# Gated cross-conditioning, top-two routing and a mixture of self-attention experts

A Trainium2 kernel in raw Bass, and a series of changes to it. Each change is traced through the code, then its result is given.

The first phase loops over the batches: it normalises `x`, attends to the windowed context, adds a tanh term to `acc`, and computes router logits, from which the top-two `gates` follow. The second phase runs one unit per expert and batch: projections, a bf16 split of q and k into packed columns, scores, exponentials, values and an output projection added into `acc`. The tensor engine writes eight PSUM tensors, the vector and scalar engines empty them, GpSimd builds the packed columns, and the sync queue moves weights, activations and the rows of maxima. The two shared banks in `psM` follow a static schedule in which `misc_ps` counts writes and `misc_free` counts emptyings. Everything else is ordered by counting semaphores, with `Step` making an engine wait for its own earlier instruction.

## The inputs

The reference program's inputs, by name, type and shape:

~~~text
x: float32 [8, 256, 256]
ctx_1024: float32 [8, 77, 256]
condB_pt: float32 [8]
_lenS2: int32 [8]
L0_xcond_W_a: float32 [256, 256]
L0_xcond_W_c: float32 [256, 512]
L0_ffn_rW1: float32 [128, 256]
L0_ffn_rb1: float32 [128]
L0_ffn_ln_g: float32 [128]
L0_ffn_ln_b: float32 [128]
L0_ffn_rW2: float32 [8, 128]
L0_ffn_rb2: float32 [8]
L0_ffn_qW: float32 [8, 256, 256]
L0_ffn_qb: float32 [8, 256]
L0_ffn_kW: float32 [8, 256, 256]
L0_ffn_kb: float32 [8, 256]
L0_ffn_vW: float32 [8, 256, 256]
L0_ffn_vb: float32 [8, 256]
L0_ffn_oW: float32 [8, 256, 256]
L0_ffn_ob: float32 [8, 256]
~~~

## The kernel

This version passes the check below.

~~~python
from contextlib import ExitStack
import concourse.bass as bass
from concourse import mybir
ALU = mybir.AluOpType
ACT = mybir.ActivationFunctionType
AX = mybir.AxisListType
F32 = mybir.dt.float32
BF16 = mybir.dt.bfloat16
I32 = mybir.dt.int32
class Step:
    def __init__(self, eng, sem):
        self.eng, self.sem, self.done = eng, sem, 0
    def begin(self, turn, per):
        self.turn, self.per, self.local = turn, per, 0
    def __call__(self, ins, apart=None):
        self.local += 1
        ins.then_inc(self.sem, 1)
        self.eng.wait_ge(self.sem, self.turn * self.per + (self.done + self.local))
        if apart:
            apart(self.eng)
    def end(self, turns):
        assert self.local == self.per, self.local
        self.done += turns * self.per
def pixart_block(nc, x, ctx_e, ctx_t, p_t, src_len, waT, wcT, rw1T, rb1, ln_g, ln_b, rw2T, rb2,
                 qwT, qb, kwT, kb, vwT, vb, owT, ob, out):
    B, S, E = x.shape
    L = ctx_e.shape[1]
    NE = qwT.shape[0]
    R = rw1T.shape[1]
    H = 16
    D = E // H
    P = 128
    TT = S // P
    KT = E // P
    NT = B * TT
    G = 4
    NG = H // G
    V1 = D + 1
    KR = 6 * D
    KM = KR + 2
    SCALE = float(D) ** -0.5
    WINDOW, DEV_POW, NEG, EPS = 16.0, 128.0, 1e9, 1e-5
    assert TT == 2 and KT == 2 and NG == 4 and E == H * D and NE % 2 == 0 and R == P
    NJ = NE // 2
    SLOTS = [(0, 0), (1, 0), (0, 1), (1, 1), (0, 2), (2, 0)]
    with ExitStack() as st:
        def sb(name, shape, dt=F32):
            return st.enter_context(nc.sbuf_tensor(name, shape, dt))
        def psum(name):
            return st.enter_context(nc.psum_tensor(name, [P, 512], F32))
        def sem(name):
            return st.enter_context(nc.semaphore(name))
        acc = sb("acc", [P, NT, E])
        xT = sb("xT", [P, B, KT, S])
        gates = sb("gates", [P, NE * NT])
        ident = sb("ident", [P, P])
        ident_bf = sb("ident_bf", [P, P], BF16)
        enc = sb("enc", [L, E])
        encT = sb("encT", [P, KT, B * L])
        wa = sb("wa", [P, KT, E])
        wc = sb("wc", [P, 2 * KT, E])
        waenc = sb("waenc", [P, KT, B * L])
        pt = sb("pt", [P, B])
        len_i = sb("len_i", [P, B], I32)
        len_f = sb("len_f", [P, B])
        w_start = sb("w_start", [P, B])
        w_end = sb("w_end", [P, B])
        idx = sb("idx", [P, L])
        keep = sb("keep", [P, B, L])
        keep2 = sb("keep2", [P, B, L])
        fill = sb("fill", [P, B, L])
        gauss = sb("gauss", [P, B, L])
        rw1 = sb("rw1", [P, KT, R])
        rw2 = sb("rw2", [R, NE])
        rb1_b = sb("rb1_b", [P, R])
        lng_b = sb("lng_b", [P, R])
        lnb_b = sb("lnb_b", [P, R])
        rb2_b = sb("rb2_b", [P, NE])
        obr = sb("obr", [NE, E])
        mhalf = sb("mhalf", [P, TT])
        carry = sb("carry", [P, 16])
        stats = sb("stats", [P, TT, 6])
        mv = sb("mv", [P, TT, 2])
        veps = sb("veps", [P, TT])
        rstd = sb("rstd", [P, TT])
        hn = sb("hn", [P, TT, E])
        hnT = sb("hnT", [P, KT, S])
        sc = sb("sc", [P, TT, L])
        smx = sb("smx", [P, TT])
        ssum = sb("ssum", [P, TT])
        al = sb("al", [P, TT, L])
        alT = sb("alT", [L, S])
        cxT = sb("cxT", [P, KT, S])
        th = sb("th", [P, TT, E])
        rh = sb("rh", [P, TT, R])
        rhT = sb("rhT", [P, S])
        lg = sb("lg", [P, NT, NE])
        rank = sb("rank", [P, NE])
        pr = sb("pr", [P, NT, NE])
        pr2 = sb("pr2", [P, NT, NE])
        eq = sb("eq", [P, NT, NE])
        oh1 = sb("oh1", [P, NT, NE])
        oh2 = sb("oh2", [P, NT, NE])
        r1 = sb("r1", [P, NT])
        r2 = sb("r2", [P, NT])
        r3 = sb("r3", [P, NT])
        gt = sb("gt", [P, NT, NE])
        gT = sb("gT", [NE, NT, P])
        xs = [sb(f"xs{p}", [P, KT, S]) for p in range(2)]
        wqkv = [sb(f"wqkv{p}", [P, 3, KT, E]) for p in range(2)]
        bqkv = [sb(f"bqkv{p}", [P, 3, E]) for p in range(2)]
        wo = [sb(f"wo{p}", [P, KT, E]) for p in range(2)]
        q32 = sb("q32", [P, TT * H, D])
        k32 = sb("k32", [P, TT * H, D])
        res = sb("res", [P, TT * H, D])
        qpack = sb("qpack", [P, TT * H, KR], BF16)
        kpack = sb("kpack", [P, TT * H, KM], BF16)
        Qp = [sb(f"Qp{p}", [KM, H, S], BF16) for p in range(2)]
        Kp = [sb(f"Kp{p}", [KM, H, S], BF16) for p in range(2)]
        vaug = [sb(f"vaug{p}", [P, TT, H, V1]) for p in range(2)]
        negm = [sb(f"negm{p}", [P, TT, G]) for p in range(2)]
        mhl = [sb(f"mhl{p}", [P, TT, 2 * G], BF16) for p in range(2)]
        mT = [sb(f"mT{p}", [2 * G, S], BF16) for p in range(2)]
        NP_ = 4
        pexp = [sb(f"pexp{n}", [P, TT, S]) for n in range(NP_)]
        oun = sb("oun", [P, NG, S])
        rcp = sb("rcp", [P, TT, H])
        rgt = sb("rgt", [P, TT, H])
        onm = sb("onm", [P, TT, H, D])
        onT = sb("onT", [P, KT, S])
        NS = 3
        S_BANK, BACK = (0, 1, 2, 1), (4, 2, 4, 2)
        psS = [psum(f"psS{n}") for n in range(NS)]
        psT = [psum(f"psT{n}") for n in range(2)]
        psV = psum("psV")
        psM = [psum("psA"), psum("psB")]
        x_in, const_in, bc_in, enc_in = sem("x_in"), sem("const_in"), sem("bc_in"), sem("enc_in")
        w_in, wo_in, mrow_in, stored = sem("w_in"), sem("wo_in"), sem("mrow_in"), sem("stored")
        xs_in = [sem(f"xs_in{p}") for p in range(2)]
        ident_made, iota_made, pool_step = sem("ident_made"), sem("iota_made"), sem("pool_step")
        dve_step = sem("dve_step")
        masks_made, gauss_arg, gauss_made = sem("masks_made"), sem("gauss_arg"), sem("gauss_made")
        waenc_ps, waenc_made = sem("waenc_ps"), sem("waenc_made")
        var_made, rstd_made = sem("var_made"), sem("rstd_made")
        hn_made, hnT_ps, hnT_made = sem("hn_made"), sem("hnT_ps"), sem("hnT_made")
        score_ps, smax_made, sexp_made = sem("score_ps"), sem("smax_made"), sem("sexp_made")
        al_made, alT_ps, alT_made = sem("al_made"), sem("alT_ps"), sem("alT_made")
        cx_ps, cx_made, co_ps, tanh_made = sem("cx_ps"), sem("cx_made"), sem("co_ps"), sem("tanh_made")
        rh_ps, rh_made, rhT_ps, rhT_made, lg_ps = (sem("rh_ps"), sem("rh_made"), sem("rhT_ps"),
                                                   sem("rhT_made"), sem("lg_ps"))
        lsub_made, lexp_made, gt_made, gT_ps, gT_made, ob_ps, ob_added = (
            sem("lsub_made"), sem("lexp_made"), sem("gt_made"), sem("gT_ps"), sem("gT_made"),
            sem("ob_ps"), sem("ob_added"))
        xT_kept = sem("xT_kept")
        s_ps, max_made, t_ps, exp_made = sem("s_ps"), sem("max_made"), sem("t_ps"), sem("exp_made")
        pv_ps, oun_made = sem("pv_ps"), sem("oun_made")
        misc_ps = [sem("miscA_ps"), sem("miscB_ps")]
        misc_free = [sem("miscA_free"), sem("miscB_free")]
        mhl_made = sem("mhl_made")
        split_made = sem("split_made")
        ROW = [("v", 0, 0), ("m", 1, 1),
               ("m", 2, 0), ("k", 0, 1), ("q", 0, 0), ("k", 1, 1), ("q", 1, 0),
               ("m", 3, 1), ("k", 2, 0), ("q", 2, 1), ("k", 3, 0), ("q", 3, 1),
               ("m", 0, 0), ("pq", 0, 1), ("pk", 0, 0), ("t1", 0, 1), ("t1", 1, 0), ("t2", 0, 1), ("o", 0, 0)]
        AHEAD = {"pq": 2, "pk": 2, "v": 1, "k": 1, "q": 1}
        BEFORE = ([("pq", 0, -2), ("pk", 0, -2), ("v", 0, -1)]
                  + [(w, g, -1) for g in range(NG) for w in "kq"] + [("pq", 0, -1), ("pk", 0, -1), ("m", 0, -1)])
        bank_of = {(w, g): b for w, g, b in ROW}
        order_of = {(w, g): [e[:2] for e in ROW if e[2] == b].index((w, g)) for w, g, b in ROW}
        per_row = [sum(b == n for _, _, b in ROW) for n in range(2)]
        use_before, used = {}, [0, 0]
        for w, g, row in BEFORE:
            use_before[(w, g, row)] = used[bank_of[(w, g)]]
            used[bank_of[(w, g)]] += 1
        def use(what, g, u):
            row = u - (1 if what == "m" and g == 0 else AHEAD.get(what, 0))
            b = bank_of[(what, g)]
            if isinstance(row, int) and row < 0:
                return b, use_before[(what, g, row)]
            return b, row * per_row[b] + (used[b] + order_of[(what, g)])
        def bank_written(eng, what, g, u):
            b, n = use(what, g, u)
            eng.wait_ge(misc_ps[b], n + 1)
            return psM[b], misc_free[b]
        def open_bank(pe, what, g, u):
            b, n = use(what, g, u)
            if not (isinstance(n, int) and n == 0):
                pe.wait_ge(misc_free[b], n)
            return psM[b], misc_ps[b]
        def emptied(eng, what, g, u):
            b, n = use(what, g, u)
            eng.wait_ge(misc_free[b], n + 1)
        S_AHEAD = [(2, 0), (3, 0), (0, 1), (1, 1)]
        block = st.enter_context(nc.Block())
        carried = [0]
        def apart(eng):
            carried[0] += 1
            c = carried[0] % 8
            if eng.engine == nc.vector.engine:
                eng.memset(carry[:, c:c + 1], 0.0)
            else:
                eng.tensor_tensor(carry[:, 8 + c:9 + c], mhalf[:, 0:1], mhalf[:, 0:1], ALU.mult)
        @block.sync
        def _(sp):
            sp.dma_start(acc[:], x.rearrange("b (t p) e -> p (b t) e", p=P)).then_inc(x_in, 16)
            sp.dma_start(pt[:], p_t.partition_broadcast(P)).then_inc(bc_in, 16)
            sp.dma_start(len_i[:], src_len.partition_broadcast(P)).then_inc(bc_in, 16)
            for dst, src in ((encT, ctx_t.rearrange("(k p) n -> p k n", p=P)),
                             (wa, waT.rearrange("(k p) n -> p k n", p=P)),
                             (wc, wcT.rearrange("(k p) n -> p k n", p=P)),
                             (rw1, rw1T.rearrange("(k p) n -> p k n", p=P)),
                             (rw2, rw2T), (obr, ob),
                             (rb1_b, rb1.partition_broadcast(P)), (lng_b, ln_g.partition_broadcast(P)),
                             (lnb_b, ln_b.partition_broadcast(P)), (rb2_b, rb2.partition_broadcast(P))):
                sp.dma_start(dst[:], src).then_inc(const_in, 16)
            with sp.Fori(0, B) as b:
                sp.wait_ge(x_in, 16)
                sp.wait_ge(cx_ps, b)
                sp.dma_start(enc[:], ctx_e[b]).then_inc(enc_in, 16)
            loads = [0]
            def load_qkv(p, jo):
                e = 2 * jo + p
                for n, (w, bias) in enumerate(((qwT, qb), (kwT, kb), (vwT, vb))):
                    sp.dma_start(wqkv[p][:, n], w[e].rearrange("(k p) o -> p k o", p=P)).then_inc(w_in, 16)
                    sp.dma_start(bqkv[p][:, n], bias[e].partition_broadcast(P)).then_inc(w_in, 16)
                loads[0] += 6 * 16
                sp.wait_ge(w_in, loads[0])
            def load_o(p, jo):
                sp.dma_start(wo[p][:], owT[2 * jo + p].rearrange("(k p) o -> p k o", p=P)).then_inc(wo_in, 16)
            def load_x(p, b):
                sp.dma_start(xs[p][:], xT[:, b]).then_inc(xs_in[p], 16)
            def send_max(p, g, u):
                emptied(sp, "m", g, u)
                n = 4 * u + g
                if not (isinstance(n, int) and n == 0):
                    sp.wait_ge(mrow_in, 16 * n)
                sp.dma_start(Qp[p][KR:KM, G * g:G * g + G, :], mT[g % 2][:]).then_inc(mrow_in, 16)
            for p in range(2):
                load_qkv(p, 0)
                load_o(p, 0)
            sp.wait_ge(wo_in, 32)
            sp.wait_ge(xT_kept, B)
            load_x(0, 0)
            load_x(1, 0)
            send_max(0, 0, 0)
            def row(jo, b, p):
                u = 2 * b + (2 * B * jo + p)
                send_max(p, 1, u)
                last = isinstance(b, int) and b == B - 1
                if last and jo + 1 < NJ:
                    load_qkv(p, jo + 1)
                load_x(p, 0 if last else b + 1)
                send_max(p, 2, u)
                send_max(p, 3, u)
                send_max(1 - p, 0, u + 1)
            for jo in range(NJ):
                for p in range(2):
                    row(jo, 0, p)
                with sp.Fori(1, B - 1) as b:
                    for p in range(2):
                        row(jo, b, p)
                for p in range(2):
                    row(jo, B - 1, p)
                    if jo + 1 < NJ:
                        bank, n = use("o", 0, 2 * B * (jo + 1) - 2 + p)
                        sp.wait_ge(misc_ps[bank], n + 1)
                        load_o(p, jo + 1)
                        if p == 1:
                            sp.wait_ge(wo_in, 32 * (jo + 2))
            emptied(sp, "o", 0, NE * B - 1)
            sp.dma_start(out.rearrange("b (t p) e -> p (b t) e", p=P), acc[:]).then_inc(stored, 16)
            sp.wait_ge(stored, 16)
            for p in range(2):
                sp.wait_ge(xs_in[p], 8 * NE * B + 16)
            sp.wait_ge(mrow_in, 16 * (4 * NE * B + 1))
        @block.gpsimd
        def _(pool):
            own = Step(pool, pool_step)
            own.begin(0, 3)
            own(pool.memset(ident[:], 0.0))
            own(pool.affine_select(out=ident[:], in_=ident[:], compare_op=ALU.not_equal, fill=1.0, base=0,
                                   pattern=[[-1, P]], channel_multiplier=1))
            pool.tensor_copy(ident_bf[:], ident[:]).then_inc(ident_made, 1)
            pool.iota(idx[:], pattern=[[1, L]], base=0, channel_multiplier=0,
                      allow_small_or_imprecise_dtypes=True).then_inc(iota_made, 1)
            pool.iota(rank[:], pattern=[[-1, NE]], base=NE, channel_multiplier=0,
                      allow_small_or_imprecise_dtypes=True).then_inc(iota_made, 1)
            pool.memset(kpack[:, :, KR:KM], 1.0)
            for p in range(2):
                pool.memset(vaug[p][:, :, :, D:V1], 1.0)
            own(pool.memset(mhalf[:], -0.5))
            own.end(1)
            with pool.Fori(0, B) as b:
                for n in range(3):
                    pool.wait_ge(var_made, 3 * b + (n + 1))
                    pool.tensor_tensor(rstd[:], veps[:], mhalf[:], ALU.pow).then_inc(rstd_made, 1)
                    if n == 1:
                        pool.wait_ge(hnT_made, 2 * b + 2)
                        apart(pool)
                        pool.tensor_copy(xT[:, b], hnT[:]).then_inc(xT_kept, 1)
            def slots(pack, which, m):
                at = [n for n, s in enumerate(SLOTS) if s[which] == m]
                if len(at) == 3 and at[1] - at[0] != at[2] - at[1]:
                    groups = [at[:2], at[2:]]
                else:
                    groups = [at]
                for g in groups:
                    step = D * (g[1] - g[0]) if len(g) > 1 else D
                    v = pack[:, :, D * g[0]:D * g[0] + D] if len(g) == 1 else \
                        pack[:, :, D * g[0]:D * g[0] + step * len(g)].rearrange(
                            "p n (c r) -> p n c r", c=len(g))[:, :, :, 0:D] \
                        if D * g[0] + step * len(g) <= pack.shape[2] else None
                    assert v is not None
                    yield v, len(g)
            def split(x32, pack, which, u, n, steps):
                emptied(pool, ("pq", "pk")[n], 0, u)
                apart(pool)
                last = None
                for m in range(3):
                    first = True
                    for v, k in slots(pack, which, m):
                        src = (x32 if m == 0 else res)[:]
                        if m == 2:
                            lead = pack[:, :, lead_col:lead_col + D]
                            last = pool.tensor_tensor(v, res[:], lead, ALU.subtract)
                        else:
                            if k > 1:
                                src = src.unsqueeze(2).to_broadcast([P, TT * H, k, D])
                            last = pool.tensor_copy(v, src)
                            if first:
                                steps(last, apart)
                                first = False
                    if m < 2:
                        lead_col = D * [i for i, s in enumerate(SLOTS) if s[which] == m][0]
                    if m == 0:
                        steps(pool.tensor_tensor(res[:], x32[:], pack[:, :, lead_col:lead_col + D], ALU.subtract),
                              apart)
                last.then_inc(split_made, 1)
            def unit(u, turn):
                own.begin(turn, 6)
                split(q32, qpack, 1, u, 0, own)
                split(k32, kpack, 0, u, 1, own)
            for u in range(2):
                unit(u, 0)
                own.end(1)
            with pool.Fori(0, NE * B) as i:
                unit(i + 2, i)
            own.end(NE * B)
        @block.tensor
        def _(pe):
            pe.wait_ge(ident_made, 1)
            pe.wait_ge(const_in, 16 * 10)
            half = B * L // 2
            for m in range(KT):
                for c in range(2):
                    for k in range(KT):
                        mm = pe.matmul(psS[0][:, 0:half] if (m, c) == (0, 0) else
                                       [psS[1], psS[2], psT[0]][2 * m + c - 1][:, 0:half],
                                       wa[:, k, m * P:m * P + P], encT[:, k, c * half:c * half + half],
                                       start=(k == 0), stop=(k == KT - 1))
                    mm.then_inc(waenc_ps, 1)
            pe.wait_ge(waenc_made, 4)
            with pe.Fori(0, B) as b:
                def turn(ps):
                    for k in range(KT):
                        for t in range(TT):
                            mm = pe.transpose(ps[:, k * S + t * P:k * S + t * P + P],
                                              hn[:, t, k * P:k * P + P], ident[:])
                    mm.then_inc(hnT_ps, 1)
                pe.wait_ge(hn_made, 2 * b + 1)
                turn(psS[0])
                pe.wait_ge(hnT_made, 2 * b + 1)
                for t in range(TT):
                    for k in range(KT):
                        mm = pe.matmul(psS[1][:, t * L:t * L + L], hnT[:, k, t * P:t * P + P],
                                       waenc[:, k, bass.ds(b * L, L)], start=(k == 0), stop=(k == KT - 1))
                mm.then_inc(score_ps, 1)
                pe.wait_ge(al_made, b + 1)
                for t in range(TT):
                    mm = pe.transpose(psS[2][0:L, t * P:t * P + P], al[:, t, :], ident[:])
                mm.then_inc(alT_ps, 1)
                pe.wait_ge(alT_made, b + 1)
                pe.wait_ge(enc_in, 16 * b + 16)
                for k in range(KT):
                    mm = pe.matmul(psT[0][:, k * S:k * S + S], enc[:, k * P:k * P + P], alT[:],
                                   start=True, stop=True)
                mm.then_inc(cx_ps, 1)
                pe.wait_ge(cx_made, b + 1)
                for t in range(TT):
                    for k in range(2 * KT):
                        src = cxT if k < KT else hnT
                        mm = pe.matmul(psT[1][:, t * E:t * E + E], src[:, k % KT, t * P:t * P + P], wc[:, k, :],
                                       start=(k == 0), stop=(k == 2 * KT - 1))
                mm.then_inc(co_ps, 1)
                pe.wait_ge(hn_made, 2 * b + 2)
                turn(psS[0])
                pe.wait_ge(hnT_made, 2 * b + 2)
                for t in range(TT):
                    for k in range(KT):
                        mm = pe.matmul(psS[1][:, t * R:t * R + R], hnT[:, k, t * P:t * P + P], rw1[:, k, :],
                                       start=(k == 0), stop=(k == KT - 1))
                mm.then_inc(rh_ps, 1)
                pe.wait_ge(rh_made, b + 1)
                for t in range(TT):
                    mm = pe.transpose(psS[2][:, t * P:t * P + P], rh[:, t, :], ident[:])
                mm.then_inc(rhT_ps, 1)
                pe.wait_ge(rhT_made, b + 1)
                for t in range(TT):
                    mm = pe.matmul(psV[:, t * NE:t * NE + NE], rhT[:, t * P:t * P + P], rw2[:],
                                   start=True, stop=True)
                mm.then_inc(lg_ps, 1)
            pe.wait_ge(gt_made, 1)
            banks = [psS[0], psS[1], psS[2], psT[0]]
            for t in range(NT):
                mm = pe.transpose(banks[t // 4][0:NE, (t % 4) * P:(t % 4) * P + P], gt[:, t, :], ident[:])
            mm.then_inc(gT_ps, 1)
            pe.wait_ge(gT_made, 1)
            for b in range(B):
                if b > 1:
                    pe.wait_ge(ob_added, b - 1)
                for t in range(TT):
                    mm = pe.matmul(psM[b % 2][:, t * E:t * E + E], gT[:, TT * b + t, :], obr[:],
                                   start=True, stop=True)
                mm.then_inc(ob_ps, 1)
            pe.wait_ge(ob_added, B)
            def project(what, n, p, u):
                ps, written = open_bank(pe, what, 0, u)
                for t in range(TT):
                    for k in range(KT):
                        mm = pe.matmul(ps[:, t * E:t * E + E], xs[p][:, k, t * P:t * P + P], wqkv[p][:, n, k, :],
                                       start=(k == 0), stop=(k == KT - 1))
                mm.then_inc(written, 1)
            def pack(what, g, u):
                src, rows = (kpack, KM) if what == "k" else (qpack, KR)
                pe.wait_ge(split_made, 2 * u + (2 if what == "k" else 1))
                ps, written = open_bank(pe, what, g, u)
                for h in range(G):
                    for t in range(TT):
                        c = h * S + t * P
                        mm = pe.transpose(ps[:].bitcast(BF16)[0:rows, c:c + P], src[:, t * H + G * g + h, :],
                                          ident_bf[:])
                mm.then_inc(written, 1)
            def turn_max(g, u):
                pe.wait_ge(mhl_made, 4 * u + g + 1)
                ps, written = open_bank(pe, "m", g, u)
                for t in range(TT):
                    mm = pe.transpose(ps[:].bitcast(BF16)[0:2 * G, t * P:t * P + P], mhl[g % 2][:, t, :], ident_bf[:])
                mm.then_inc(written, 1)
            def scores(p, g, j, u):
                h = G * g + j
                if j == 0 and g < 2:
                    emptied(pe, "k", g, u)
                    emptied(pe, "q", g, u)
                n = H * u + h
                back = BACK[j]
                if not (isinstance(n, int) and n < back):
                    pe.wait_ge(max_made, n - back + 1)
                for t in range(TT):
                    mm = pe.matmul(psS[S_BANK[j]][:, t * S:t * S + S], Qp[p][0:KR, h, t * P:t * P + P],
                                   Kp[p][0:KR, h, :], start=True, stop=True)
                mm.then_inc(s_ps, 1)
            def scores_T(p, h, u):
                for k in range(TT):
                    mm = pe.matmul(psT[h % 2][:, k * S:k * S + S], Kp[p][0:KM, h, k * P:k * P + P],
                                   Qp[p][0:KM, h, :], start=True, stop=True)
                mm.then_inc(t_ps, 1)
            def values(p, h, u):
                g, j = h // G, h % G
                n = 4 * u + g
                if j == 0 and not (isinstance(n, int) and n == 0):
                    pe.wait_ge(oun_made, n)
                pe.wait_ge(exp_made, 16 * u + h + 1)
                for k in range(TT):
                    mm = pe.matmul(psV[32 * j:32 * j + V1, (g % 2) * S:(g % 2) * S + S],
                                   vaug[p][:, k, h, :], pexp[h % NP_][:, k, :],
                                   start=(k == 0), stop=(k == TT - 1))
                if j == G - 1:
                    mm.then_inc(pv_ps, 1)
            pe.wait_ge(xs_in[0], 16)
            project("pq", 0, 0, 0)
            project("pk", 1, 0, 0)
            project("v", 2, 0, 0)
            for g in range(NG):
                pack("k", g, 0)
                pack("q", g, 0)
            pe.wait_ge(xs_in[1], 16)
            project("pq", 0, 1, 1)
            project("pk", 1, 1, 1)
            for j in range(G):
                scores(0, 0, j, 0)
            turn_max(0, 0)
            for j in range(G):
                scores(0, 1, j, 0)
            def row(u, p):
                for g in range(NG):
                    sg, du = S_AHEAD[g]
                    su, spar = u + du, (p + du) % 2
                    pe.wait_ge(mrow_in, 64 * u + 16 * (g + 1))
                    for j in range(G):
                        scores(spar, sg, j, su)
                        h = G * g + j
                        scores_T(p, h, u)
                        if j > 0:
                            values(p, h - 1, u)
                        if j == 1:
                            mg, md = [(1, 0), (2, 0), (3, 0), (0, 1)][g]
                            turn_max(mg, u + md)
                        if j == 2:
                            if g == 0:
                                project("v", 2, 1 - p, u + 1)
                            elif g == 3:
                                pe.wait_ge(xs_in[p], 8 * (u - p) + 32)
                                project("pq", 0, p, u + 2)
                            else:
                                pack("k", 2 * g - 2, u + 1)
                                pack("q", 2 * g - 2, u + 1)
                    if g == 3:
                        project("pk", 1, p, u + 2)
                    elif g > 0:
                        pack("k", 2 * g - 1, u + 1)
                        pack("q", 2 * g - 1, u + 1)
                    values(p, G * g + G - 1, u)
                pe.wait_ge(oun_made, 4 * u + 4)
                for t in range(TT):
                    ps, written = open_bank(pe, "t1", t, u)
                    for g in range(NG):
                        mm = pe.transpose(ps[:, g * P:g * P + P], oun[:, g, t * P:t * P + P], ident[:])
                    mm.then_inc(written, 1)
                emptied(pe, "t1", 0, u)
                emptied(pe, "t1", 1, u)
                ps, written = open_bank(pe, "t2", 0, u)
                for k in range(KT):
                    for t in range(TT):
                        mm = pe.transpose(ps[:, k * S + t * P:k * S + t * P + P],
                                          onm[:, t, k * H // KT:(k + 1) * H // KT, :].rearrange("p h d -> p (h d)"),
                                          ident[:])
                mm.then_inc(written, 1)
                emptied(pe, "t2", 0, u)
                ps, written = open_bank(pe, "o", 0, u)
                for t in range(TT):
                    for k in range(KT):
                        mm = pe.matmul(ps[:, t * E:t * E + E], onT[:, k, t * P:t * P + P], wo[p][:, k, :],
                                       start=(k == 0), stop=(k == KT - 1))
                mm.then_inc(written, 1)
            with pe.Fori(0, NE * B // 2) as i:
                for p in range(2):
                    row(2 * i + p, p)
        @block.scalar
        def _(act):
            act.wait_ge(gauss_arg, 1)
            act.activation(gauss[:], gauss[:], ACT.Exp, scale=-1.0 / DEV_POW).then_inc(gauss_made, 1)
            half = B * L // 2
            for n in range(4):
                act.wait_ge(waenc_ps, n + 1)
                src = [psS[0], psS[1], psS[2], psT[0]][n]
                act.activation(waenc[:, n // 2, (n % 2) * half:(n % 2) * half + half], src[:, 0:half],
                               ACT.Copy).then_inc(waenc_made, 1)
            with act.Fori(0, B) as b:
                act.wait_ge(hnT_ps, 2 * b + 1)
                act.wait_ge(xT_kept, b)
                act.activation(hnT[:].rearrange("p k s -> p (k s)"), psS[0][:], ACT.Copy).then_inc(hnT_made, 1)
                act.wait_ge(smax_made, b + 1)
                for t in range(TT):
                    ins = act.activation(sc[:, t, :], sc[:, t, :], ACT.Exp, bias=smx[:, t:t + 1],
                                         accum_out=ssum[:, t:t + 1])
                    ins.then_inc(sexp_made, 1)
                act.wait_ge(alT_ps, b + 1)
                act.activation(alT[:], psS[2][0:L, 0:S], ACT.Copy).then_inc(alT_made, 1)
                act.wait_ge(cx_ps, b + 1)
                act.activation(cxT[:].rearrange("p k s -> p (k s)"), psT[0][:], ACT.Copy).then_inc(cx_made, 1)
                act.wait_ge(co_ps, b + 1)
                act.activation(th[:].rearrange("p k s -> p (k s)"), psT[1][:], ACT.Tanh).then_inc(tanh_made, 1)
                act.wait_ge(hnT_ps, 2 * b + 2)
                act.activation(hnT[:].rearrange("p k s -> p (k s)"), psS[0][:], ACT.Copy).then_inc(hnT_made, 1)
                act.wait_ge(rhT_ps, b + 1)
                act.activation(rhT[:], psS[2][:, 0:S], ACT.Copy).then_inc(rhT_made, 1)
            act.wait_ge(lsub_made, 1)
            act.activation(pr[:], lg[:], ACT.Exp).then_inc(lexp_made, 1)
            act.wait_ge(gT_ps, 1)
            for n in range(4):
                last = act.activation(gT[:, 4 * n:4 * n + 4, :].rearrange("p a b -> p (a b)"),
                                      [psS[0], psS[1], psS[2], psT[0]][n][0:NE, :], ACT.Copy)
            last.then_inc(gT_made, 1)
            def keep_q(p, g, u):
                ps, free = bank_written(act, "q", g, u)
                act.activation(Qp[p][0:KR, G * g:G * g + G, :].rearrange("p h s -> p (h s)"),
                               ps[:].bitcast(BF16)[0:KR, :], ACT.Copy).then_inc(free, 1)
            def keep_max(g, u):
                ps, free = bank_written(act, "m", g, u)
                n = 4 * u + g
                if not (isinstance(n, int) and n < 2):
                    act.wait_ge(mrow_in, 16 * (n - 1))
                act.activation(mT[g % 2][:], ps[:].bitcast(BF16)[0:2 * G, 0:S], ACT.Copy).then_inc(free, 1)
            for g in range(NG):
                keep_q(0, g, 0)
            keep_max(0, 0)
            def row(u, p):
                for g in range(NG):
                    for j in range(G):
                        h = G * g + j
                        act.wait_ge(t_ps, 16 * u + h + 1)
                        n = 16 * u + h
                        act.activation(pexp[h % NP_][:].rearrange("p k s -> p (k s)"), psT[h % 2][:],
                                       ACT.Exp, scale=SCALE).then_inc(exp_made, 1)
                        if j == 1:
                            mg, md = [(1, 0), (2, 0), (3, 0), (0, 1)][g]
                            keep_max(mg, u + md)
                        if j == 2 and g in (1, 2):
                            keep_q(1 - p, 2 * g - 2, u + 1)
                    if g in (1, 2):
                        keep_q(1 - p, 2 * g - 1, u + 1)
                    act.wait_ge(pv_ps, 4 * u + g + 1)
                    act.activation(oun[:, g, :], psV[:, (g % 2) * S:(g % 2) * S + S], ACT.Copy).then_inc(oun_made, 1)
                ps, free = bank_written(act, "t2", 0, u)
                act.activation(onT[:].rearrange("p k s -> p (k s)"), ps[:], ACT.Copy).then_inc(free, 1)
            with act.Fori(0, NE * B // 2) as i:
                for p in range(2):
                    row(2 * i + p, p)
        @block.vector
        def _(dve):
            own = Step(dve, dve_step)
            own.begin(0, 8)
            dve.memset(psV[:], 0.0)
            dve.wait_ge(iota_made, 2)
            dve.wait_ge(bc_in, 32)
            own(dve.tensor_scalar(w_start[:], pt[:], -WINDOW, 0.0, ALU.add, ALU.max))
            own(dve.tensor_scalar(w_end[:], pt[:], WINDOW, None, ALU.add))
            own(dve.tensor_copy(len_f[:], len_i[:]))
            own(dve.tensor_tensor(w_end[:], w_end[:], len_f[:], ALU.min))
            idx_b = idx[:].unsqueeze(1).to_broadcast([P, B, L])
            def per_batch(a):
                return a[:].unsqueeze(2).to_broadcast([P, B, L])
            own(dve.tensor_tensor(keep[:], idx_b, per_batch(w_start), ALU.is_ge))
            own(dve.tensor_tensor(keep2[:], idx_b, per_batch(w_end), ALU.is_le))
            own(dve.tensor_tensor(keep[:], keep[:], keep2[:], ALU.mult))
            dve.tensor_scalar(fill[:], keep[:], NEG, -NEG, ALU.mult, ALU.add)
            own(dve.tensor_tensor(gauss[:], idx_b, per_batch(pt), ALU.subtract))
            dve.tensor_tensor(gauss[:], gauss[:], gauss[:], ALU.mult).then_inc(gauss_arg, 1)
            own.end(1)
            dve.wait_ge(gauss_made, 1)
            dve.wait_ge(x_in, 16)
            dve.wait_ge(const_in, 160)
            def stats_of(tiles, n, b):
                for t in range(TT):
                    last = dve.bn_stats(stats[:, t, :], tiles[t])
                own(last, apart)
                for t in range(TT):
                    last = dve.bn_aggr(mv[:, t, :], stats[:, t, :])
                own(last)
                dve.tensor_scalar(veps[:], mv[:, :, 1], EPS, None, ALU.add).then_inc(var_made, 1)
                dve.wait_ge(rstd_made, 3 * b + (n + 1))
            def normalise(dst, tiles):
                for t in range(TT):
                    last = dve.tensor_scalar(dst[:, t, :], tiles[t], mv[:, t, 0:1], rstd[:, t:t + 1],
                                             ALU.subtract, ALU.mult)
                return last
            with dve.Fori(0, B) as b:
                own.begin(b, 16)
                tiles = [acc[:, TT * b + t, :] for t in range(TT)]
                stats_of(tiles, 0, b)
                normalise(hn, tiles).then_inc(hn_made, 1)
                dve.wait_ge(score_ps, b + 1)
                kb_ = keep[:, bass.ds(b, 1), :].to_broadcast([P, TT, L])
                fb_ = fill[:, bass.ds(b, 1), :].to_broadcast([P, TT, L])
                own(dve.tensor_tensor(sc[:], psS[1][:, 0:TT * L].rearrange("p (t l) -> p t l", t=TT), kb_, ALU.mult))
                own(dve.tensor_tensor(sc[:], sc[:], fb_, ALU.add))
                dve.tensor_reduce(smx[:], sc[:], AX.X, ALU.max, negate=True).then_inc(smax_made, 1)
                dve.wait_ge(sexp_made, TT * b + TT)
                own(dve.reciprocal(ssum[:], ssum[:]))
                own(dve.tensor_tensor(sc[:], sc[:], ssum[:].unsqueeze(2).to_broadcast([P, TT, L]), ALU.mult))
                dve.tensor_tensor(al[:], sc[:], gauss[:, bass.ds(b, 1), :].to_broadcast([P, TT, L]),
                                  ALU.mult).then_inc(al_made, 1)
                dve.wait_ge(tanh_made, b + 1)
                own(dve.tensor_tensor(acc[:, bass.ds(TT * b, TT), :], acc[:, bass.ds(TT * b, TT), :], th[:], ALU.add),
                    apart)
                stats_of(tiles, 1, b)
                normalise(hn, tiles).then_inc(hn_made, 1)
                dve.wait_ge(rh_ps, b + 1)
                rtiles = [rh[:, t, :] for t in range(TT)]
                own(dve.tensor_tensor(rh[:], psS[1][:, 0:TT * R].rearrange("p (t r) -> p t r", t=TT),
                                      rb1_b[:].unsqueeze(1).to_broadcast([P, TT, R]), ALU.add))
                stats_of(rtiles, 2, b)
                own(normalise(rh, rtiles))
                own(dve.tensor_tensor(rh[:], rh[:], lng_b[:].unsqueeze(1).to_broadcast([P, TT, R]), ALU.mult))
                own(dve.tensor_tensor(rh[:], rh[:], lnb_b[:].unsqueeze(1).to_broadcast([P, TT, R]), ALU.add))
                dve.tensor_scalar(rh[:], rh[:], 0.0, None, ALU.max).then_inc(rh_made, 1)
                dve.wait_ge(lg_ps, b + 1)
                own(dve.tensor_tensor(lg[:, bass.ds(TT * b, TT), :],
                                      psV[:, 0:TT * NE].rearrange("p (t e) -> p t e", t=TT),
                                      rb2_b[:].unsqueeze(1).to_broadcast([P, TT, NE]), ALU.add))
            own.end(B)
            def per_token(a):
                return a[:].unsqueeze(2).to_broadcast([P, NT, NE])
            rank_b = rank[:].unsqueeze(1).to_broadcast([P, NT, NE])
            own.begin(0, 18)
            own(dve.tensor_reduce(r1[:], lg[:], AX.X, ALU.max))
            dve.tensor_tensor(lg[:], lg[:], per_token(r1), ALU.subtract).then_inc(lsub_made, 1)
            dve.wait_ge(lexp_made, 1)
            own(dve.reduce_sum(r2[:], pr[:], AX.X))
            own(dve.reciprocal(r2[:], r2[:]))
            own(dve.tensor_tensor(pr[:], pr[:], per_token(r2), ALU.mult))
            def pick(src, top, one_hot):
                own(dve.tensor_reduce(top[:], src[:], AX.X, ALU.max))
                own(dve.tensor_tensor(eq[:], src[:], per_token(top), ALU.is_equal))
                own(dve.tensor_tensor(eq[:], eq[:], rank_b, ALU.mult))
                own(dve.tensor_reduce(r3[:], eq[:], AX.X, ALU.max))
                own(dve.tensor_tensor(one_hot[:], eq[:], per_token(r3), ALU.is_equal))
            pick(pr, r1, oh1)
            own(dve.scalar_tensor_tensor(pr2[:].rearrange("p a b -> p (a b)"), oh1[:].rearrange("p a b -> p (a b)"),
                                         -2.0, pr[:].rearrange("p a b -> p (a b)"), ALU.mult, ALU.add))
            pick(pr2, r2, oh2)
            own(dve.tensor_tensor(r1[:], r1[:], r2[:], ALU.add))
            own(dve.reciprocal(r1[:], r1[:]))
            own(dve.tensor_tensor(oh1[:], oh1[:], oh2[:], ALU.add))
            own.end(1)
            own.begin(0, 2)
            own(dve.tensor_tensor(oh1[:], oh1[:], pr[:], ALU.mult))
            dve.tensor_tensor(gt[:], oh1[:], per_token(r1), ALU.mult).then_inc(gt_made, 1)
            dve.wait_ge(gt_made, 1)
            own(dve.tensor_copy(gates[:].rearrange("p (e t) -> p t e", e=NE), gt[:]))
            own.end(1)
            for b in range(B):
                dve.wait_ge(ob_ps, b + 1)
                a = acc[:, TT * b:TT * b + TT, :]
                dve.tensor_tensor(a, a, psM[b % 2][:].rearrange("p (t e) -> p t e", t=TT),
                                  ALU.add).then_inc(ob_added, 1)
            def keep_32(what, n, dst, p, u):
                ps, free = bank_written(dve, what, 0, u)
                if not (isinstance(u, int) and u == 0):
                    dve.wait_ge(split_made, 2 * u)
                dve.tensor_tensor(dst[:].rearrange("p (t h) d -> p t (h d)", t=TT),
                                  ps[:].rearrange("p (t e) -> p t e", t=TT),
                                  bqkv[p][:, n, :].unsqueeze(1).to_broadcast([P, TT, E]),
                                  ALU.add).then_inc(free, 1)
            def keep_v(p, u):
                ps, free = bank_written(dve, "v", 0, u)
                dve.tensor_tensor(vaug[p][:, :, :, 0:D], ps[:].rearrange("p (t h d) -> p t h d", t=TT, h=H),
                                  bqkv[p][:, 2, :].rearrange("p (h d) -> p h d", h=H).unsqueeze(1)
                                  .to_broadcast([P, TT, H, D]), ALU.add).then_inc(free, 1)
            def keep_k(p, g, u):
                ps, free = bank_written(dve, "k", g, u)
                dve.tensor_copy(Kp[p][0:KM, G * g:G * g + G, :].rearrange("p h s -> p (h s)"),
                                ps[:].bitcast(BF16)[0:KM, :]).then_inc(free, 1)
            def head_max(g, j, u):
                dve.wait_ge(s_ps, 16 * u + G * g + j + 1)
                dve.tensor_reduce(negm[g % 2][:, :, j], psS[S_BANK[j]][:].rearrange("p (t s) -> p t s", t=TT), AX.X,
                                  ALU.max, negate=True).then_inc(max_made, 1)
            def split_max(g, u):
                dve.wait_ge(max_made, 16 * u + G * g + G)
                own(dve.tensor_copy(mhl[g % 2][:, :, 0:G], negm[g % 2][:]))
                dve.tensor_tensor(mhl[g % 2][:, :, G:2 * G], negm[g % 2][:], mhl[g % 2][:, :, 0:G],
                                  ALU.subtract).then_inc(mhl_made, 1)
            own.begin(0, 2)
            keep_32("pq", 0, q32, 0, 0)
            keep_32("pk", 1, k32, 0, 0)
            keep_v(0, 0)
            for g in range(NG):
                keep_k(0, g, 0)
            keep_32("pq", 0, q32, 1, 1)
            keep_32("pk", 1, k32, 1, 1)
            for g in range(2):
                for j in range(G):
                    head_max(g, j, 0)
                split_max(g, 0)
            own.end(1)
            def row(u, p, e, tile):
                for g in range(NG):
                    sg, du = S_AHEAD[g]
                    for j in range(G):
                        head_max(sg, j, u + du)
                        if j == 2:
                            if g == 0:
                                keep_v(1 - p, u + 1)
                            elif g == 3:
                                keep_32("pq", 0, q32, p, u + 2)
                            else:
                                keep_k(1 - p, 2 * g - 2, u + 1)
                    split_max(sg, u + du)
                    if g == 3:
                        keep_32("pk", 1, k32, p, u + 2)
                    elif g > 0:
                        keep_k(1 - p, 2 * g - 1, u + 1)
                for t in range(TT):
                    ps, free = bank_written(dve, "t1", t, u)
                    heads = ps[:].rearrange("p (h c) -> p h c", h=H)
                    own(dve.reciprocal(rcp[:, t, :], heads[:, :, D]))
                    own(dve.tensor_scalar(rgt[:, t, :], rcp[:, t, :], gates[:, bass.ds(e * NT + tile + t, 1)], None, ALU.mult))
                    dve.tensor_tensor(onm[:, t], heads[:, :, 0:D],
                                      rgt[:, t, :].unsqueeze(2).to_broadcast([P, H, D]), ALU.mult).then_inc(free, 1)
                ps, free = bank_written(dve, "o", 0, u)
                a = acc[:, bass.ds(tile, TT), :]
                dve.tensor_tensor(a, a, ps[:].rearrange("p (t e) -> p t e", t=TT), ALU.add).then_inc(free, 1)
            with dve.Fori(0, NJ) as jo:
                with dve.Fori(0, B) as b:
                    own.begin(jo * B + b, 2 * (NG + 2 * TT))
                    for p in range(2):
                        row(2 * B * jo + 2 * b + p, p, 2 * jo + p, TT * b)
            own.end(NJ * B)
def kernel(**inputs):
    import numpy as np
    import concourse.bacc as bacc
    from concourse.bass_utils import run_bass_kernel_spmd
    def turned(a):
        return np.ascontiguousarray(np.swapaxes(a, -1, -2))
    i = {k: np.asarray(v) for k, v in inputs.items()}
    f = {n: i["L0_ffn_" + n] for n in ("rW1", "rb1", "ln_g", "ln_b", "rW2", "rb2", "qW", "qb", "kW", "kb",
                                       "vW", "vb", "oW", "ob")}
    ctx = i["ctx_1024"]
    arrays = {
        "x": i["x"], "ctx_e": ctx,
        "ctx_t": np.ascontiguousarray(ctx.transpose(2, 0, 1).reshape(ctx.shape[2], -1)),
        "p_t": i["condB_pt"], "src_len": i["_lenS2"],
        "waT": turned(i["L0_xcond_W_a"]), "wcT": turned(i["L0_xcond_W_c"]),
        "rw1T": turned(f["rW1"]), "rb1": f["rb1"], "ln_g": f["ln_g"], "ln_b": f["ln_b"],
        "rw2T": turned(f["rW2"]), "rb2": f["rb2"],
        "qwT": turned(f["qW"]), "qb": f["qb"], "kwT": turned(f["kW"]), "kb": f["kb"],
        "vwT": turned(f["vW"]), "vb": f["vb"], "owT": turned(f["oW"]), "ob": f["ob"],
    }
    nc = bacc.Bacc("TRN2", target_bir_lowering=False, num_devices=1)
    args = {n: nc.dram_tensor("in_" + n, a.shape, mybir.dt.from_np(a.dtype), kind="ExternalInput").ap()
            for n, a in arrays.items()}
    out = nc.dram_tensor("out_0", i["x"].shape, F32, kind="ExternalOutput").ap()
    pixart_block(nc, out=out, **args)
    r = run_bass_kernel_spmd(nc, [{"in_" + n: np.ascontiguousarray(a) for n, a in arrays.items()}], core_ids=[0])
    return r.results[0]["out_0"]
~~~

## The check

Each version is built for the chip and then run in the instruction-level simulator with its race detector on. The run must end, and the outputs must be finite and agree with the reference within bounds. A version can fail by a data race (a PSUM bank conflict among them), a semaphore race, a deadlock, NaN or inf, wrong values, a read of memory that it has not written, or a refusal by the build. The simulator fills memory that was never written with NaN and refuses most reads of bytes that still belong to an earlier tile.

## Change 1, to the kernel above

~~~diff
--- before.py
+++ after.py
@@ -78,7 +78,6 @@
         rb2_b = sb("rb2_b", [P, NE])
         obr = sb("obr", [NE, E])
         mhalf = sb("mhalf", [P, TT])
-        carry = sb("carry", [P, 16])
         stats = sb("stats", [P, TT, 6])
         mv = sb("mv", [P, TT, 2])
         veps = sb("veps", [P, TT])
@@ -135,8 +134,7 @@
         psV = psum("psV")
         psM = [psum("psA"), psum("psB")]
         x_in, const_in, bc_in, enc_in = sem("x_in"), sem("const_in"), sem("bc_in"), sem("enc_in")
-        w_in, wo_in, mrow_in, stored = sem("w_in"), sem("wo_in"), sem("mrow_in"), sem("stored")
-        xs_in = [sem(f"xs_in{p}") for p in range(2)]
+        w_in, wo_in, xs_in, mrow_in, stored = sem("w_in"), sem("wo_in"), sem("xs_in"), sem("mrow_in"), sem("stored")
         ident_made, iota_made, pool_step = sem("ident_made"), sem("iota_made"), sem("pool_step")
         dve_step = sem("dve_step")
         masks_made, gauss_arg, gauss_made = sem("masks_made"), sem("gauss_arg"), sem("gauss_made")
@@ -192,14 +190,8 @@
             eng.wait_ge(misc_free[b], n + 1)
         S_AHEAD = [(2, 0), (3, 0), (0, 1), (1, 1)]
         block = st.enter_context(nc.Block())
-        carried = [0]
         def apart(eng):
-            carried[0] += 1
-            c = carried[0] % 8
-            if eng.engine == nc.vector.engine:
-                eng.memset(carry[:, c:c + 1], 0.0)
-            else:
-                eng.tensor_tensor(carry[:, 8 + c:9 + c], mhalf[:, 0:1], mhalf[:, 0:1], ALU.mult)
+            eng.nop()
         @block.sync
         def _(sp):
             sp.dma_start(acc[:], x.rearrange("b (t p) e -> p (b t) e", p=P)).then_inc(x_in, 16)
@@ -228,12 +220,9 @@
             def load_o(p, jo):
                 sp.dma_start(wo[p][:], owT[2 * jo + p].rearrange("(k p) o -> p k o", p=P)).then_inc(wo_in, 16)
             def load_x(p, b):
-                sp.dma_start(xs[p][:], xT[:, b]).then_inc(xs_in[p], 16)
+                sp.dma_start(xs[p][:], xT[:, b]).then_inc(xs_in, 16)
             def send_max(p, g, u):
                 emptied(sp, "m", g, u)
-                n = 4 * u + g
-                if not (isinstance(n, int) and n == 0):
-                    sp.wait_ge(mrow_in, 16 * n)
                 sp.dma_start(Qp[p][KR:KM, G * g:G * g + G, :], mT[g % 2][:]).then_inc(mrow_in, 16)
             for p in range(2):
                 load_qkv(p, 0)
@@ -251,6 +240,8 @@
                     load_qkv(p, jo + 1)
                 load_x(p, 0 if last else b + 1)
                 send_max(p, 2, u)
+                if isinstance(b, int) and b == 0 and p == 1 and jo > 0:
+                    sp.wait_ge(wo_in, 32 * (jo + 1))
                 send_max(p, 3, u)
                 send_max(1 - p, 0, u + 1)
             for jo in range(NJ):
@@ -266,12 +257,11 @@
                         sp.wait_ge(misc_ps[bank], n + 1)
                         load_o(p, jo + 1)
                         if p == 1:
-                            sp.wait_ge(wo_in, 32 * (jo + 2))
+                            sp.wait_ge(wo_in, 32 * (jo + 1) + 16)
             emptied(sp, "o", 0, NE * B - 1)
             sp.dma_start(out.rearrange("b (t p) e -> p (b t) e", p=P), acc[:]).then_inc(stored, 16)
             sp.wait_ge(stored, 16)
-            for p in range(2):
-                sp.wait_ge(xs_in[p], 8 * NE * B + 16)
+            sp.wait_ge(xs_in, 16 * (NE * B + 2))
             sp.wait_ge(mrow_in, 16 * (4 * NE * B + 1))
         @block.gpsimd
         def _(pool):
@@ -476,14 +466,14 @@
                                    start=(k == 0), stop=(k == TT - 1))
                 if j == G - 1:
                     mm.then_inc(pv_ps, 1)
-            pe.wait_ge(xs_in[0], 16)
+            pe.wait_ge(xs_in, 16)
             project("pq", 0, 0, 0)
             project("pk", 1, 0, 0)
             project("v", 2, 0, 0)
             for g in range(NG):
                 pack("k", g, 0)
                 pack("q", g, 0)
-            pe.wait_ge(xs_in[1], 16)
+            pe.wait_ge(xs_in, 32)
             project("pq", 0, 1, 1)
             project("pk", 1, 1, 1)
             for j in range(G):
@@ -509,7 +499,7 @@
                             if g == 0:
                                 project("v", 2, 1 - p, u + 1)
                             elif g == 3:
-                                pe.wait_ge(xs_in[p], 8 * (u - p) + 32)
+                                pe.wait_ge(xs_in, 16 * (u + 3))
                                 project("pq", 0, p, u + 2)
                             else:
                                 pack("k", 2 * g - 2, u + 1)
~~~

The change merges the two `xs_in` semaphores into one, drops `send_max`'s wait on `mrow_in`, splits the `wo_in` wait in two and makes `apart` a `nop`. Two things are to be checked: whether each count awaited on `xs_in` and `wo_in` can be reached only by the loads it stands for, and whether each `send_max` is issued only after the previous one has fully counted on `mrow_in`.

`load_x(0, 0)` and `load_x(1, 0)` stand next to each other on the sync queue with no wait between them, and both now carry `.then_inc(xs_in, 16)`. The tensor engine's first `pe.wait_ge(xs_in, 16)` stands for the load of `xs[0]`, which `project("pq", 0, 0, 0)` reads. The Trainium skill's page "DMA: Bandwidth & Descriptors" says that the SDMA engines of a transfer count separately, and that two DMAs in flight on one semaphore can fill each other's count. Eight increments from each load make 16 with `xs[0]` incomplete, so this wait is a semaphore race. The wait `32 * (jo + 1) + 16` on `wo_in` stands after a whole expert pair, far behind the first projection.

Send n + 1 waits through `emptied` for `keep_max`, which waits for `turn_max`. The tensor engine reaches that transpose only past `pe.wait_ge(mrow_in, 64 * u + 16 * (g + 1))`, the full count of sends 0 to n. The sends stay one at a time; the merged `xs_in` decides.

Verdict: it fails with a semaphore race.

Result: the version failed with a semaphore race.

~~~text
SemaphoreRace: PE (I-842) waits for semaphore $106 xs_in >= 16, which can be met by SP (I-97) (incremented it to 16) and also by SP (I-98) (incremented it to 32): on hardware the wait may pass after either.
~~~

## Change 2, to the kernel above

~~~diff
--- before.py
+++ after.py
@@ -78,7 +78,7 @@
         rb2_b = sb("rb2_b", [P, NE])
         obr = sb("obr", [NE, E])
         mhalf = sb("mhalf", [P, TT])
-        carry = sb("carry", [P, 16])
+        carry = sb("carry", [P, 2])
         stats = sb("stats", [P, TT, 6])
         mv = sb("mv", [P, TT, 2])
         veps = sb("veps", [P, TT])
@@ -192,14 +192,11 @@
             eng.wait_ge(misc_free[b], n + 1)
         S_AHEAD = [(2, 0), (3, 0), (0, 1), (1, 1)]
         block = st.enter_context(nc.Block())
-        carried = [0]
         def apart(eng):
-            carried[0] += 1
-            c = carried[0] % 8
-            if eng.engine == nc.vector.engine:
-                eng.memset(carry[:, c:c + 1], 0.0)
+            if eng is nc.vector or eng.engine == nc.vector.engine:
+                eng.memset(carry[:, 0:1], 0.0)
             else:
-                eng.tensor_tensor(carry[:, 8 + c:9 + c], mhalf[:, 0:1], mhalf[:, 0:1], ALU.mult)
+                eng.tensor_tensor(carry[:, 1:2], mhalf[:, 0:1], mhalf[:, 0:1], ALU.mult)
         @block.sync
         def _(sp):
             sp.dma_start(acc[:], x.rearrange("b (t p) e -> p (b t) e", p=P)).then_inc(x_in, 16)
~~~

The change shrinks `carry` to two columns, so that `apart` always writes one fixed column on the vector engine and another on GpSimd. Two things are to be checked: whether repeated writes of the same `carry` column need no order beyond that of their own engine, and whether the test in `apart` sends each engine to its own column.

Each `split` has three stepped instructions, and the setup leaves `pool_step` at 3. In unit 0 the third step of `split(q32, ...)` therefore waits for 6, and `apart` then writes `carry[:, 1:2]`. Behind it come the closing `ALU.subtract`, counted on `split_made`, then `emptied` for "pk", a wait for `misc_free[0]` at 1, and the next `apart`, which writes `carry[:, 1:2]` again.

The awaited 6 covers the copy in front of the first write, not that write. `misc_free[0]` is counted by the vector engine's `keep_32`, which for unit 0 awaits no GpSimd count, and GpSimd never waits on `split_made`. No semaphore orders the two writes, so the check meets a data race on `carry`. A chip would not be harmed: both writes store 0.25 and no line reads `carry`.

The engine test itself holds: `eng.engine == nc.vector.engine` is true only in the vector block, so column 0 belongs to it and column 1 to GpSimd. Between two vector `apart` calls stands a stepped instruction issued after the first, so column 0 is ordered.

Verdict: it fails with a data race.

Result: the version failed with a data race.

~~~text
RaceCondition: Single-core race (core 0)
WRITE(carry) without proper synchronization with prior op WRITE(carry) which is Pool instruction #62, but this WRITE is only synchronized with Pool instructions through #61.
Prior Instruction I-859 :  PL TensorTensor wait:S[pool_step]>=6 out=[dt.float32@carry_set+1:[[2, 128], [1, 1]]] in=[dt.float32@mhalf_set:[[2, 128], [1, 1]], dt.float32@mhalf_set:[[2, 128], [1, 1]]] op=AluOpType.mult 
Current Instruction I-862 :  PL TensorTensor wait:S[miscA_free]>=1 out=[dt.float32@carry_set+1:[[2, 128], [1, 1]]] in=[dt.float32@mhalf_set:[[2, 128], [1, 1]], dt.float32@mhalf_set:[[2, 128], [1, 1]]] op=AluOpType.mult 
~~~

## Change 3, to the kernel above

~~~diff
--- before.py
+++ after.py
@@ -466,9 +466,8 @@
                 mm.then_inc(t_ps, 1)
             def values(p, h, u):
                 g, j = h // G, h % G
-                n = 4 * u + g
-                if j == 0 and not (isinstance(n, int) and n == 0):
-                    pe.wait_ge(oun_made, n)
+                if j == 0 and g > 0:
+                    pe.wait_ge(oun_made, 4 * u + g)
                 pe.wait_ge(exp_made, 16 * u + h + 1)
                 for k in range(TT):
                     mm = pe.matmul(psV[32 * j:32 * j + V1, (g % 2) * S:(g % 2) * S + S],
@@ -557,7 +556,6 @@
                                ACT.Copy).then_inc(waenc_made, 1)
             with act.Fori(0, B) as b:
                 act.wait_ge(hnT_ps, 2 * b + 1)
-                act.wait_ge(xT_kept, b)
                 act.activation(hnT[:].rearrange("p k s -> p (k s)"), psS[0][:], ACT.Copy).then_inc(hnT_made, 1)
                 act.wait_ge(smax_made, b + 1)
                 for t in range(TT):
~~~

The change makes `values` wait on `oun_made` only for groups after the first, and drops the scalar engine's wait on `xT_kept` before it writes `hnT`. Two things are to be checked: whether the copies of `psV` into `oun` are finished before the next unit's first `values`, and whether GpSimd's copy of `hnT` into `xT` is finished before the next batch overwrites `hnT`.

For g = 0 `values` writes columns 0 to S of `psV`, and the scalar engine copies each group out into `oun` and counts `oun_made`, four per unit. At g = 0 the removed wait asked for `4 * u`. The previous row has already executed `pe.wait_ge(oun_made, 4 * u + 4)` with its own u, one lower, ahead of its "t1" transposes; that is the same number. Matmuls start in program order, so the first `values` of a unit comes behind all four copies. For unit 0 the number is 0.

The scalar engine's first write of `hnT` in batch b waits for `hnT_ps` at 2b + 1. That transpose waits for `hn_made` at 2b + 1, and its `normalise` stands behind `rstd_made` at 3b + 1, which GpSimd counts on a `pow` issued after the `xT` copy of batch b - 1. By the Trainium skill's page "GPSIMD Engine Reference", each core finishes its share before starting the next instruction, and completion needs all eight cores. The counted `pow` thus implies the finished copy, and `xT_kept` added nothing.

Verdict: it passes the check.

Result: the version passed the check.

## Change 4, to the kernel above

~~~diff
--- before.py
+++ after.py
@@ -213,8 +213,8 @@
                              (rb1_b, rb1.partition_broadcast(P)), (lng_b, ln_g.partition_broadcast(P)),
                              (lnb_b, ln_b.partition_broadcast(P)), (rb2_b, rb2.partition_broadcast(P))):
                 sp.dma_start(dst[:], src).then_inc(const_in, 16)
-            with sp.Fori(0, B) as b:
-                sp.wait_ge(x_in, 16)
+            sp.dma_start(enc[:], ctx_e[0]).then_inc(enc_in, 16)
+            with sp.Fori(1, B) as b:
                 sp.wait_ge(cx_ps, b)
                 sp.dma_start(enc[:], ctx_e[b]).then_inc(enc_in, 16)
             loads = [0]
~~~

The change issues the first load of `enc` ahead of the loop, starts the loop at batch 1 and removes the sync queue's wait on `x_in`. Two things are to be checked: whether each later load of `enc` starts only after the matmuls that read the previous batch's contents, and whether every access to `acc`, the final store included, is still ordered after the load of `x`.

`Fori(1, B)` runs b from 1 to B - 1, as the use of `sp.Fori(1, B - 1)` between rows 0 and B - 1 shows for an exclusive end. Load b waits for `cx_ps` at b, which the tensor engine counts on the last matmul of batch b - 1 that reads `enc`. Matmuls complete in program order, so both reads of `enc` are done. Those matmuls themselves wait for `enc_in` at `16 * b + 16` with their own b, so one load is fully counted before the next is issued. Apart from `x_in`, the first load had only the trivial count `cx_ps` >= 0, and it overwrites nothing.

`acc` is touched by the load of `x`, by the vector engine and by the final store. The vector block has its own `dve.wait_ge(x_in, 16)` ahead of its first use of `acc`. The store follows `emptied(sp, "o", 0, NE * B - 1)`, counted by the vector engine's last addition into `acc`, which stands behind that wait. The loads of `enc` touch neither `x` nor `acc`, so the sync queue's own wait carried no order that is lost.

Verdict: it passes the check.

Result: the version passed the check.

## Change 5, on top of change 4

~~~diff
--- before.py
+++ after.py
@@ -557,7 +557,6 @@
                                ACT.Copy).then_inc(waenc_made, 1)
             with act.Fori(0, B) as b:
                 act.wait_ge(hnT_ps, 2 * b + 1)
-                act.wait_ge(xT_kept, b)
                 act.activation(hnT[:].rearrange("p k s -> p (k s)"), psS[0][:], ACT.Copy).then_inc(hnT_made, 1)
                 act.wait_ge(smax_made, b + 1)
                 for t in range(TT):
@@ -587,9 +586,6 @@
                                ps[:].bitcast(BF16)[0:KR, :], ACT.Copy).then_inc(free, 1)
             def keep_max(g, u):
                 ps, free = bank_written(act, "m", g, u)
-                n = 4 * u + g
-                if not (isinstance(n, int) and n < 2):
-                    act.wait_ge(mrow_in, 16 * (n - 1))
                 act.activation(mT[g % 2][:], ps[:].bitcast(BF16)[0:2 * G, 0:S], ACT.Copy).then_inc(free, 1)
             for g in range(NG):
                 keep_q(0, g, 0)
~~~

The change removes two scalar-engine waits, the one on `xT_kept` before `hnT` is written and the one on `mrow_in` in `keep_max`. Two things are to be checked: whether GpSimd has finished copying `hnT` into `xT` before the next batch's write of `hnT`, and whether the DMA reading `mT[g % 2]` has finished before `keep_max` writes that buffer again.

GpSimd copies `hnT` into `xT` in batch b - 1, between its second and third `pow`. The scalar engine overwrites `hnT` in batch b after `hnT_ps` reaches 2b + 1. The transposes counted there wait for `hn_made` at 2b + 1, and the vector engine's `normalise` behind it waits for `rstd_made` at 3b + 1. GpSimd counts that on the first `pow` of batch b, issued after the copy. A GpSimd instruction completes only when all eight cores are done, and each core finishes its share of one instruction before it starts the next, so the copy has ended.

Number the maxima n = 4u + g; `mT[g % 2]` is reused every second n, so the DMA to outlast is send n - 2. `keep_max` n waits for the transpose `turn_max` n. The tensor engine issues it in the group before, past `pe.wait_ge(mrow_in, 64 * u + 16 * (g + 1))`, which equals 16n for this n. Each send waits for the full count of its predecessors, so 16n means sends 0 to n - 1 have landed, and the removed `16 * (n - 1)` was the weaker wait.

Verdict: it passes the check.

Result: the version passed the check.

## Change 6, on top of change 3

~~~diff
--- before.py
+++ after.py
@@ -192,14 +192,8 @@
             eng.wait_ge(misc_free[b], n + 1)
         S_AHEAD = [(2, 0), (3, 0), (0, 1), (1, 1)]
         block = st.enter_context(nc.Block())
-        carried = [0]
         def apart(eng):
-            carried[0] += 1
-            c = carried[0] % 8
-            if eng.engine == nc.vector.engine:
-                eng.memset(carry[:, c:c + 1], 0.0)
-            else:
-                eng.tensor_tensor(carry[:, 8 + c:9 + c], mhalf[:, 0:1], mhalf[:, 0:1], ALU.mult)
+            eng.wait_ge(ident_made, 1)
         @block.sync
         def _(sp):
             sp.dma_start(acc[:], x.rearrange("b (t p) e -> p (b t) e", p=P)).then_inc(x_in, 16)
@@ -585,9 +579,6 @@
                                ps[:].bitcast(BF16)[0:KR, :], ACT.Copy).then_inc(free, 1)
             def keep_max(g, u):
                 ps, free = bank_written(act, "m", g, u)
-                n = 4 * u + g
-                if not (isinstance(n, int) and n < 2):
-                    act.wait_ge(mrow_in, 16 * (n - 1))
                 act.activation(mT[g % 2][:], ps[:].bitcast(BF16)[0:2 * G, 0:S], ACT.Copy).then_inc(free, 1)
             for g in range(NG):
                 keep_q(0, g, 0)
~~~

The change turns `apart` into a wait on `ident_made` and removes the wait on `mrow_in` from `keep_max`. Two things are to be checked: whether semaphore waits alone order every read that follows an `apart` call behind its writer, and whether the DMA out of `mT[g % 2]` has finished before `keep_max` overwrites that buffer.

On the vector engine `apart` follows `wait_ge` on `dve_step` in `Step`: behind the last `bn_stats` before `bn_aggr`, and behind the addition into `acc` before `bn_stats`. On GpSimd it follows `hnT_made`, `misc_free` through `emptied`, or `pool_step`. Each is counted by the writer of what is read next, on completion. The Trainium skill's page "VectorE: DVE Perf Modes" lists a semaphore as enough, alone, to make a same-engine read fresh, and a completion wait also joins the GpSimd cores. The new `ident_made` wait is for 1, which GpSimd counts in its setup before it meets any `apart`, so it blocks nothing, and `carry` is no longer written.

For maximum n = 4u + g, `keep_max` writes `mT[g % 2]`, last read by send n - 2. It waits for `turn_max` n, and the tensor engine issues that transpose past a wait on `mrow_in` of `64 * u + 16 * (g + 1)` in the preceding group, which is 16n. `send_max` keeps its own wait for 16 times its number, so sends run singly and 16n includes send n - 2.

Verdict: it passes the check.

Result: the version passed the check.

## Change 7, on top of change 6

~~~diff
--- before.py
+++ after.py
@@ -193,7 +193,10 @@
         S_AHEAD = [(2, 0), (3, 0), (0, 1), (1, 1)]
         block = st.enter_context(nc.Block())
         def apart(eng):
-            eng.wait_ge(ident_made, 1)
+            if eng is nc.vector or eng.engine == nc.vector.engine:
+                eng.memset(carry[:, 0:1], 0.0)
+            else:
+                eng.tensor_tensor(carry[:, 1:2], mhalf[:, 0:1], mhalf[:, 0:1], ALU.mult)
         @block.sync
         def _(sp):
             sp.dma_start(acc[:], x.rearrange("b (t p) e -> p (b t) e", p=P)).then_inc(x_in, 16)
@@ -207,8 +210,8 @@
                              (rb1_b, rb1.partition_broadcast(P)), (lng_b, ln_g.partition_broadcast(P)),
                              (lnb_b, ln_b.partition_broadcast(P)), (rb2_b, rb2.partition_broadcast(P))):
                 sp.dma_start(dst[:], src).then_inc(const_in, 16)
-            with sp.Fori(0, B) as b:
-                sp.wait_ge(x_in, 16)
+            sp.dma_start(enc[:], ctx_e[0]).then_inc(enc_in, 16)
+            with sp.Fori(1, B) as b:
                 sp.wait_ge(cx_ps, b)
                 sp.dma_start(enc[:], ctx_e[b]).then_inc(enc_in, 16)
             loads = [0]
~~~

The change makes `apart` write a fixed column of `carry` on each engine, and moves the first load of `enc` out of its loop without the wait on `x_in`. Two things are to be checked: whether repeated writes to one `carry` column are safe in their engine's own order, and whether the loads of `enc` and the accesses to `acc` stay ordered without the sync queue's `x_in` wait.

`carry` has 16 columns, but `apart` now writes only column 0 on the vector engine and column 1 on GpSimd. In unit 0 the third step of `split(q32, ...)` waits for `pool_step` at 6, three from setup plus three, and its `apart` writes `carry[:, 1:2]`. The `ALU.subtract` that counts `split_made` follows, then `emptied` for "pk" waits for `misc_free[0]` at 1, and the opening `apart` of `split(k32, ...)` writes `carry[:, 1:2]` again.

The count 6 comes from the copy ahead of the first write. `misc_free[0]` comes from the vector engine's first `keep_32` into `k32`, which awaits no `split_made` in unit 0. Nothing ahead of the second write waits for the first, so the second is a data race on `carry`. A chip would lose nothing, since both store 0.25 and no line reads the buffer.

The other place holds. Loads of `enc` from b = 1 wait for `cx_ps` at b, past the reads of batch b - 1. The vector engine's own `x_in` wait precedes its uses of `acc`, and the store waits for its last addition.

Verdict: it fails with a data race.

Result: the version failed with a data race.

~~~text
RaceCondition: Single-core race (core 0)
WRITE(carry) without proper synchronization with prior op WRITE(carry) which is Pool instruction #62, but this WRITE is only synchronized with Pool instructions through #61.
Prior Instruction I-859 :  PL TensorTensor wait:S[pool_step]>=6 out=[dt.float32@carry_set+1:[[16, 128], [1, 1]]] in=[dt.float32@mhalf_set:[[2, 128], [1, 1]], dt.float32@mhalf_set:[[2, 128], [1, 1]]] op=AluOpType.mult 
Current Instruction I-862 :  PL TensorTensor wait:S[miscA_free]>=1 out=[dt.float32@carry_set+1:[[16, 128], [1, 1]]] in=[dt.float32@mhalf_set:[[2, 128], [1, 1]], dt.float32@mhalf_set:[[2, 128], [1, 1]]] op=AluOpType.mult 
~~~

## Change 8, to the kernel above

~~~diff
--- before.py
+++ after.py
@@ -296,7 +296,6 @@
                     pool.tensor_tensor(rstd[:], veps[:], mhalf[:], ALU.pow).then_inc(rstd_made, 1)
                     if n == 1:
                         pool.wait_ge(hnT_made, 2 * b + 2)
-                        apart(pool)
                         pool.tensor_copy(xT[:, b], hnT[:]).then_inc(xT_kept, 1)
             def slots(pack, which, m):
                 at = [n for n, s in enumerate(SLOTS) if s[which] == m]
@@ -314,7 +313,6 @@
                     yield v, len(g)
             def split(x32, pack, which, u, n, steps):
                 emptied(pool, ("pq", "pk")[n], 0, u)
-                apart(pool)
                 last = None
                 for m in range(3):
                     first = True
@@ -328,8 +326,8 @@
                                 src = src.unsqueeze(2).to_broadcast([P, TT * H, k, D])
                             last = pool.tensor_copy(v, src)
                             if first:
-                                steps(last, apart)
-                                first = False
+                                steps(last)
+                        first = False
                     if m < 2:
                         lead_col = D * [i for i, s in enumerate(SLOTS) if s[which] == m][0]
                     if m == 0:
~~~

The change removes `apart` from the GpSimd block everywhere but behind the `res` step, and moves `first = False` out of the `if first` branch in `split`. Two things are to be checked: whether the waits on `pool_step` alone order the reads of `res` and the pack columns behind their writes, and whether `emptied` and the `hnT_made` wait suffice before GpSimd reads `q32`, `k32` and `hnT`.

`first = False` now runs after every slot group, but only the first group of m = 0 and of m = 1 is stepped, as the `if first` test requires. With the `res` subtraction that makes three steps per `split` and six per `unit`, matching `own.begin(turn, 6)`. The first wait on `pool_step` puts the leading columns of m = 0 before the subtraction that reads them. The second puts `res` before the m = 1 copies, and the third puts the m = 1 columns before the m = 2 subtraction. Each count is raised on completion, which needs all eight GpSimd cores. The `res` step lies outside the diff and still passes `apart`; the m = 1 step then waits on an instruction issued behind that write of `carry`.

`emptied` waits for the `misc_free` count of the "pq" or "pk" use. The vector engine raises it on the `keep_32` that wrote `q32` or `k32`, so the data is there. `pool.wait_ge(hnT_made, 2 * b + 2)` waits for the scalar engine's second write of `hnT` in batch b, the one that `xT` takes. Both reads stand directly behind their writers' counts.

Verdict: it passes the check.

Result: the version passed the check.
